# A change to a kernel

A Trainium2 kernel in Tile for eight cores. Each change is traced through the code before it is run; then its result is given, and at the end why.

## The inputs

From the reference program:

~~~python
kernel_name = 'mk_seq_postln_d1_jaxref_r8_b1ae79'
_drawn_inputs = setup_float32
def setup_float32(seed: int=0):
    np.random.seed(seed)
    _w = jnp.asarray
    def _L0_attn_setup():
        import jax, jax.numpy as jnp
        import numpy as np
        D_MODEL = 256
        N_HEAD = 16
        HEAD_DIM = D_MODEL // N_HEAD
        SCALE = 1.0 / HEAD_DIM ** 0.5
        key = jax.random.key(0)
        kx, kq, kk, kv, ko = jax.random.split(key, 5)
        std = 1.0 / np.sqrt(D_MODEL)
        return {'x': jax.random.normal(kx, (2, 256, D_MODEL), dtype=jnp.float32), 'w_q': jax.random.normal(kq, (D_MODEL, D_MODEL), dtype=jnp.float32) * std, 'w_k': jax.random.normal(kk, (D_MODEL, D_MODEL), dtype=jnp.float32) * std, 'w_v': jax.random.normal(kv, (D_MODEL, D_MODEL), dtype=jnp.float32) * std, 'w_o': jax.random.normal(ko, (D_MODEL, D_MODEL), dtype=jnp.float32) * std}
    _L0_attn_in = _L0_attn_setup()
    def _L0_ffn_setup():
        import math
        import jax, jax.numpy as jnp
        import numpy as np
        NUM_EXPERTS = 8
        TOP_K = 2
        CAP_FACTOR = 1.25
        D_MODEL = 256
        D_HIDDEN = 1024
        B, S = (4, 256)
        key = jax.random.key(0)
        ks = jax.random.split(key, 6)
        x = jax.random.normal(ks[0], (B, S, D_MODEL), dtype=jnp.float32)
        gating_w = jax.random.normal(ks[1], (D_MODEL, NUM_EXPERTS), dtype=jnp.float32) * (1.0 / math.sqrt(D_MODEL))
        w1 = jax.random.normal(ks[2], (NUM_EXPERTS, D_MODEL, D_HIDDEN), dtype=jnp.float32) * (1.0 / math.sqrt(D_MODEL))
        b1 = jnp.zeros((NUM_EXPERTS, D_HIDDEN), dtype=jnp.float32)
        w2 = jax.random.normal(ks[3], (NUM_EXPERTS, D_HIDDEN, D_MODEL), dtype=jnp.float32) * (1.0 / math.sqrt(D_HIDDEN))
        b2 = jnp.zeros((NUM_EXPERTS, D_MODEL), dtype=jnp.float32)
        return {'x': x, 'gating_w': gating_w, 'w1': w1, 'b1': b1, 'w2': w2, 'b2': b2}
    _L0_ffn_in = _L0_ffn_setup()
    _d = {'L0_attn_x': _L0_attn_in['x'], 'L0_attn_w_q': _L0_attn_in['w_q'], 'L0_attn_w_k': _L0_attn_in['w_k'], 'L0_attn_w_v': _L0_attn_in['w_v'], 'L0_attn_w_o': _L0_attn_in['w_o'], 'L0_ffn_gating_w': _L0_ffn_in['gating_w'], 'L0_ffn_w1': _L0_ffn_in['w1'], 'L0_ffn_b1': _L0_ffn_in['b1'], 'L0_ffn_w2': _L0_ffn_in['w2'], 'L0_ffn_b2': _L0_ffn_in['b2']}
    _x0 = _d['L0_attn_x']
    _d['L0_attn_x'] = jax.random.normal(jax.random.fold_in(jax.random.key(0), 1), (16, 256, 256), dtype=_x0.dtype)
    del _x0
    return _d
def setup_float32(seed=0):
    import zlib
    import numpy as np
    out = dict(_drawn_inputs(seed))
    spreads = {'L0_ffn_b1': (0.0, 0.1), 'L0_ffn_b2': (0.0, 0.1)}
    factors = {}
    for name, (base, spread) in spreads.items():
        noise = np.random.default_rng([zlib.crc32(name.encode()), seed]).standard_normal(out[name].shape)
        drawn = base * np.exp(spread * noise) if base else spread * noise
        out[name] = jnp.asarray(drawn.astype(out[name].dtype))
    for name, factor in factors.items():
        out[name] = (out[name] * factor).astype(out[name].dtype)
    return out
def setup_inputs():
    return {k: jnp.asarray(v).astype(jnp.bfloat16) for k, v in setup_float32(0).items()}
~~~

## The kernel

This version passes the check below.

~~~python
import concourse.bass as bass
import concourse.tile as tile
from concourse import mybir
from concourse.libnrt import PhysicalAddress, get_dma_mask_from_physical, logical_to_physical_core_id
BF = mybir.dt.bfloat16
F32 = mybir.dt.float32
I32 = mybir.dt.int32
ACTF = mybir.ActivationFunctionType
OP = mybir.AluOpType
AX = mybir.AxisListType
NE = 8
SB = 96
CAP = 1280.0
def input_shard_spec():
    return {"L0_attn_x": (("core_a", "core_b", "hbm"), None, None)}
def kernel(tc, ins, outs):
    nc = tc.nc
    x_d = ins["L0_attn_x"][:, :, :].flatten_outer_dims()
    wq_d, wk_d, wv_d, wo_d = (ins["L0_attn_w_" + c] for c in "qkvo")
    gw_d = ins["L0_ffn_gating_w"]
    w1_d, b1_d, w2_d, b2_d = (ins["L0_ffn_" + c] for c in ("w1", "b1", "w2", "b2"))
    out_d = outs[0][:, :, :].flatten_outer_dims()
    from contextlib import ExitStack
    ctx = ExitStack()
    with ctx:
        cp = ctx.enter_context(tc.tile_pool(name="const", bufs=1))
        rp = ctx.enter_context(tc.tile_pool(name="rot", bufs=2))
        att = ExitStack()
        pa = att.enter_context(tc.psum_pool(name="ps_a", bufs=1))
        pools = {}
        def ct(name, shape, dt=BF):
            return cp.tile(shape, dt, name=name)
        x_tok = ct("x_tok", [128, 4, 256])
        xr = x_d.rearrange("(t p) d -> p t d", p=128)
        w_nat = {c: ct("wn_" + c, [128, 2, 256]) for c in "qkvo"}
        def wload(eng, c, d):
            eng.dma_start(out=w_nat[c][:], in_=d.rearrange("(t p) d -> p t d", p=128))
        nc.sync.dma_start(out=x_tok[:, 0:2], in_=xr[:, 0:2])
        wload(nc.scalar, "q", wq_d)
        wload(nc.sync, "k", wk_d)
        wload(nc.scalar, "v", wv_d)
        nc.sync.dma_start(out=x_tok[:, 2:4], in_=xr[:, 2:4])
        wload(nc.sync, "o", wo_d)
        gw_s = ct("gw_s", [128, 2, NE])
        nc.sync.dma_start(out=gw_s[:], in_=gw_d.rearrange("(k p) e -> p k e", p=128))
        b1_n = ct("b1_n", [64, 128])
        nc.sync.dma_start(out=b1_n[:], in_=b1_d.rearrange("e (m p) -> (e m) p", p=128))
        b2_s = ct("b2_s", [NE, 256])
        nc.sync.dma_start(out=b2_s[:], in_=b2_d[:, :])
        w1_s = [ct(f"w1_{e}", [128, 2, 1024]) for e in range(NE)]
        w2_s = [ct(f"w2_{e}", [128, 8, 256]) for e in range(NE)]
        for h in range(2):
            for e in range(4 * h, 4 * h + 4):
                nc.sync.dma_start(out=w1_s[e][:], in_=w1_d[e].rearrange("(k p) h -> p k h", p=128))
            for e in range(4 * h, 4 * h + 4):
                nc.sync.dma_start(out=w2_s[e][:], in_=w2_d[e].rearrange("(k p) d -> p k d", p=128))
            if h == 0:
                b2sel = ct("b2sel", [128, 6, 256])
                for e in range(NE):
                    r = 64 * (e % 2)
                    nc.sync.dma_start(out=b2sel[r:r + 64, e // 2, :], in_=b2_d[e:e + 1, :].to_broadcast([64, 256]))
                    r = 32 * (e % 4)
                    nc.sync.dma_start(out=b2sel[r:r + 32, 4 + e // 4, :], in_=b2_d[e:e + 1, :].to_broadcast([32, 256]))
        nc.scalar.preload_act_table_set("natural_log_exp_and_others")
        ident = ct("ident", [128, 128])
        nc.gpsimd.memset(ident[:], 1.0)
        nc.gpsimd.affine_select(out=ident[:], in_=ident[:], compare_op=OP.is_equal, fill=0.0, base=0,
                                pattern=[[-1, 128]], channel_multiplier=1)
        pmask = ct("pmask", [128, 2], F32)
        ptmp = ct("ptmp", [128, 8, 16], F32)
        nc.gpsimd.memset(ptmp[:], 0.25)
        nc.gpsimd.affine_select(out=ptmp[:], in_=ptmp[:], compare_op=OP.is_equal, fill=0.0, base=0,
                                pattern=[[-16, 8], [-1, 16]], channel_multiplier=1)
        for par in range(2):
            nc.vector.tensor_reduce(pmask[:, par:par + 1], ptmp[:].rearrange("p (j a) c -> p a j c", a=2)[:, par],
                                    AX.XY, OP.add)
        v1 = ct("v1", [128, 4, 16, 17])
        nc.gpsimd.memset(v1[:], 1.0)
        ones = ct("ones", [128, 128])
        nc.vector.memset(ones[:], 1.0)
        mean_m = ct("mean_m", [128, 128])
        nc.vector.memset(mean_m[:], 1.0 / 256)
        upper = ct("upper", [128, 128])
        nc.gpsimd.memset(upper[:], 1.0)
        nc.gpsimd.affine_select(out=upper[:], in_=upper[:], compare_op=OP.is_gt, fill=0.0, base=0,
                                pattern=[[1, 128]], channel_multiplier=-1)
        iota1 = ct("iota1", [128, SB])
        nc.gpsimd.iota(iota1[:], pattern=[[1, SB]], base=1, channel_multiplier=0, allow_small_or_imprecise_dtypes=True)
        tri = ct("tri", [128, 16], F32)
        nc.vector.memset(tri[:, 0:8], 1.0)
        nc.vector.memset(tri[:, 8:16], 0.0)
        eps_t = ct("eps_t", [128, 1], F32)
        nc.vector.memset(eps_t[:], 1e-5)
        xT = ct("xT", [128, 2, 2, 256])
        wT = {c: ct("wT_" + c, [128, 2, 256]) for c in "vo"}
        wqk = ct("wqk", [128, 2, 2, 2, 128])
        kT = ct("kT", [128, 2, 2, 256])
        qz = ct("qz", [128, 2, 2, 2, 256])
        o_tok = ct("o_tok", [128, 2, 2, 2, 128])
        oT = ct("oT", [128, 2, 2, 256])
        gwh = ct("gwh", [128, 2, NE])
        gwl = ct("gwl", [128, 2, NE])
        gwc = ct("gwc", [128, 2, NE], F32)
        g2 = ct("g2", [128, 2, NE])
        b1T = ct("b1T", [128, 64], F32)
        x1 = ct("x1", [128, 4, 256])
        lraw = ct("lraw", [128, 4, NE], F32)
        srt = ct("srt", [128, 4, NE], F32)
        mask = ct("mask", [128, 4, NE], F32)
        mask_b = ct("mask_b", [128, 4, NE])
        pm = ct("pm", [128, 4, NE], F32)
        pmx = ct("pmx", [128, 2, NE, SB])
        pos_s = ct("pos_s", [128, 4, NE], F32)
        Pa = ct("Pa", [128, 4, NE, 64])
        Pb = ct("Pb", [128, 4, NE, 32])
        wsl = ct("wsl", [128, 2, 6], F32)
        sel = ct("sel", [128, 6, NE], F32)
        nc.gpsimd.memset(sel[:], 0.0)
        for n in range(4):
            for j in range(2):
                nc.gpsimd.memset(sel[64 * j:64 * j + 64, n, 2 * n + j:2 * n + j + 1], 1.0)
        for n in range(2):
            for j in range(4):
                nc.gpsimd.memset(sel[32 * j:32 * j + 32, 4 + n, 4 * n + j:4 * n + j + 1], 1.0)
        weff = ct("weff", [128, 4, NE], F32)
        weff_b = ct("weff_b", [128, 4, NE])
        wT_s = ct("wT_s", [NE, 512])
        cnt_mine = ct("cnt_mine", [128, 3, NE], F32)
        nc.vector.memset(cnt_mine[:], 0.0)
        rz_all = ct("rz_all", [128, 2, 2, 2, 8], F32)
        cnt_all = ct("cnt_all", [128, 8, 3, NE], F32)
        mv = ct("mv", [128, 4, 2], F32)
        rstd = ct("rstd", [128, 4], F32)
        st6 = ct("st6", [128, 4, 6], F32)
        busy = {"a": 0.0, "d": 0.0}
        def dve(c):
            busy["d"] = max(busy["d"], busy["a"] - 1000) + c
            busy["a"] = max(busy["a"], busy["d"] - 2500)
        def pick(ca, cd):
            e = "a" if busy["a"] + ca <= busy["d"] + cd else "d"
            busy[e] += ca if e == "a" else cd
            lag = busy[e] - 2500
            for k in busy:
                busy[k] = max(busy[k], lag)
            return e
        def evac(*pairs, n):
            e = pick(len(pairs) * (51 + n / 1.2), len(pairs) * (65 + n / 0.96))
            for out, in_ in pairs:
                (nc.scalar.copy if e == "a" else nc.vector.tensor_copy)(out, in_)
        def evac_scale(*trips, n):
            e = pick(len(trips) * (144 + n / 1.2), len(trips) * (125 + n / 1.92))
            for out, in_, scale in trips:
                if e == "a":
                    nc.scalar.activation(out, in_, ACTF.Copy, scale=scale)
                else:
                    nc.vector.tensor_scalar(out, in_, scale, None, OP.mult)
        def evac_relu(*trips, n):
            e = pick(len(trips) * (144 + n / 1.2), len(trips) * (125 + n / 0.96))
            for out, in_, bias in trips:
                if e == "a":
                    nc.scalar.activation(out, in_, ACTF.Relu, bias=bias)
                else:
                    nc.vector.tensor_scalar(out, in_, bias, 0.0, OP.add, OP.max)
        def mt(shape, dt=F32):
            if "f" in pools:
                return pools["f"].tile(shape, dt, name="m", tag="m", bufs=2)
            return pa.tile(shape, dt, name="sc", tag="sc", bufs=6)
        def x_transpose(b, eng):
            pt = mt([128, 2, 256], BF)
            for k in range(2):
                for t in range(2):
                    nc.tensor.transpose(pt[:, k, t * 128:(t + 1) * 128], x_tok[:, 2 * b + t, k * 128:(k + 1) * 128], ident[:])
            eng(xT[:, b], pt[:])
        def w_transpose(c, eng):
            pt = mt([128, 2, 256], BF)
            for k in range(2):
                for et in range(2):
                    nc.tensor.transpose(pt[:, k, et * 128:(et + 1) * 128], w_nat[c][:, et, k * 128:(k + 1) * 128], ident[:])
            eng(wT[c][:], pt[:])
        def qk_transpose(et, act):
            if act:
                for i, c, eng in ((1, "q", nc.scalar.copy), (0, "k", nc.vector.tensor_copy)):
                    pt = mt([128, 2, 128], BF)
                    for k in range(2):
                        nc.tensor.transpose(pt[:, k, :], w_nat[c][:, et, k * 128:(k + 1) * 128], ident[:])
                    eng(wqk[:, et, i], pt[:])
            else:
                pt = mt([128, 2, 2, 128], BF)
                for i, c in enumerate("kq"):
                    for k in range(2):
                        nc.tensor.transpose(pt[:, i, k, :], w_nat[c][:, et, k * 128:(k + 1) * 128], ident[:])
                nc.vector.tensor_copy(wqk[:, et], pt[:])
        def qkproj(b, et, act):
            if act:
                pk = mt([128, 256])
                pq = mt([128, 256])
                pk, pq = pk[:], pq[:]
            else:
                p = mt([128, 2, 256])
                pk, pq = p[:, 0, :], p[:, 1, :]
            for i, o in ((1, pq), (0, pk)) if act else ((0, pk), (1, pq)):
                for k in range(2):
                    nc.tensor.matmul(o, wqk[:, et, i, k, :], xT[:, b, k, :], start=(k == 0), stop=(k == 1))
            (nc.scalar.copy if act else nc.vector.tensor_copy)(kT[:, b, et, :], pk)
            for par in range(2):
                nc.vector.tensor_scalar(qz[:, b, et, par, :], pq, pmask[:, par:par + 1], None, OP.mult)
        def vproj(b):
            p = mt([128, 2, 256])
            for t in range(2):
                for k in range(2):
                    nc.tensor.matmul(p[:, t, :], xT[:, b, k, t * 128:(t + 1) * 128], wT["v"][:, k, :],
                                     start=(k == 0), stop=(k == 1))
            nc.vector.tensor_copy(v1[:, 2 * b:2 * b + 2, :, 0:16], p[:].rearrange("p t (h c) -> p t h c", c=16))
        groups = [(b, et, kt) for b in range(2) for et in range(2) for kt in range(2)]
        pTs, ops = {}, {}
        def warm(out, n, w):
            for _ in range(n):
                nc.tensor.matmul(out[:, 0:w * 128], ones[:], ones[:].unsqueeze(1).to_broadcast([128, w, 128]),
                                 start=True, stop=True, skip_group_check=True)
        def S(g):
            b, et, kt = groups[g]
            scs = [mt([128, 512]) for _ in range(4)]
            if g == 0:
                warm(scs[0], 1, 4)
            for j in range(4):
                r = slice(32 * j, 32 * j + 32)
                nc.tensor.matmul(scs[j][:], kT[r, b, et, kt * 128:(kt + 1) * 128],
                                 qz[r, b, et, :, :].rearrange("p a q -> p (a q)"), start=True, stop=True)
            for j in range(4):
                pT = rp.tile([128, 2, 256], BF, name="pT", tag="pT", bufs=8)
                nc.scalar.activation(pT[:].rearrange("p a q -> p (a q)"), scs[j][:], ACTF.Exp)
                pTs[g, j] = pT
        def PV(g, j):
            b, et, kt = groups[g]
            if kt == 0 and j == 0:
                ops[b, et] = pa.tile([128, 2, 8, 32], F32, name="o", tag="o", bufs=2)
            o = ops[b, et]
            for par in range(2):
                hl = 2 * j + par
                for qt in range(2):
                    nc.tensor.matmul(o[:, qt, hl, 0:17], pTs[g, j][:, par, qt * 128:(qt + 1) * 128],
                                     v1[:, 2 * b + kt, 8 * et + hl, :],
                                     start=(kt == 0 and j == 0 and par == 0 and qt == 0),
                                     stop=(kt == 1 and j == 3 and par == 1 and qt == 1), skip_group_check=True)
        def keep(g, n):
            o = ops[groups[g][:2]]
            for _ in range(n):
                nc.tensor.matmul(o[:, :, :, 17:32].rearrange("p t h c -> p (t h) c"), ones[:],
                                 ones[:, 0:15].unsqueeze(1).to_broadcast([128, 16, 15]), start=False, stop=False,
                                 skip_group_check=True)
        def o_norm(b, et):
            o = ops[b, et]
            rz = rz_all[:, b, et]
            nc.vector.reciprocal(rz, o[:, :, :, 16])
            nc.vector.tensor_tensor(o_tok[:, b, et].rearrange("p t (h c) -> p t h c", c=16), o[:, :, :, 0:16],
                                    rz.unsqueeze(3).to_broadcast([128, 2, 8, 16]), OP.mult)
        oTp = {}
        def o_transpose(b, et):
            if et == 0 or b:
                oTp[b] = mt([128, 2, 256], BF)
            pt = oTp[b][:, et]
            for t in range(2):
                nc.tensor.transpose(pt[:, t * 128:(t + 1) * 128], o_tok[:, b, et, t, :], ident[:])
            if b == 0:
                nc.vector.tensor_copy(oT[:, b, et, :], pt)
            else:
                evac((oT[:, b, et, :], pt), n=128)
        def gate_prep():
            p = mt([128, NE])
            for k in range(2):
                nc.tensor.matmul(p[:], mean_m[:], gw_s[:, k, :], start=(k == 0), stop=(k == 1))
            for k in range(2):
                nc.vector.tensor_sub(gwc[:, k, :], gw_s[:, k, :], p[:])
            nc.vector.tensor_copy(gwh[:], gwc[:])
            nc.vector.tensor_sub(gwl[:], gwc[:], gwh[:])
        def gate_prep2():
            p = mt([128, 2, NE])
            for ei in range(2):
                n = 0
                for eo in range(2):
                    for w in (gwh, gwl):
                        nc.tensor.matmul(p[:, ei, :], w_nat["o"][:, eo, ei * 128:(ei + 1) * 128], w[:, eo, :],
                                         start=(n == 0), stop=(n == 3))
                        n += 1
            nc.vector.tensor_copy(g2[:], p[:])
        def b1_transpose():
            pt = mt([128, 64], BF)
            nc.tensor.transpose(pt[:], b1_n[:], ident[0:64, 0:64])
            nc.vector.tensor_copy(b1T[:], pt[:])
        smalls = {}
        def gating(b):
            T = slice(2 * b, 2 * b + 2)
            smalls[b] = mt([128, 5, NE])
            p = smalls[b][:, 0:2]
            for t in range(2):
                tt = slice(t * 128, (t + 1) * 128)
                seq = [(xT[:, b, k, tt], w[:, k, :]) for k in range(2) for w in (gwh, gwl)]
                seq += [(oT[:, b, et, tt], g2[:, et, :]) for et in range(2)]
                for i, (l, r) in enumerate(seq):
                    nc.tensor.matmul(p[:, t, :], l, r, start=(i == 0), stop=(i == len(seq) - 1))
            nc.vector.tensor_copy(lraw[:, T], p)
            for t in range(2 * b, 2 * b + 2):
                nc.vector.max(srt[:, t, :], lraw[:, t, :])
            nc.vector.tensor_tensor(mask[:, T], lraw[:, T], srt[:, T, 1:2].to_broadcast([128, 2, NE]), OP.is_ge)
            nc.vector.tensor_copy(mask_b[:, T], mask[:, T])
        rps = {}
        def wo_resid(b, pool=None):
            if "f" not in pools:
                r = pa.tile([128, 2, 256], F32, name="o", tag="o", bufs=2)
            else:
                r = pool.tile([128, 2, 256], F32, name="z", tag="z") if pool else mt([128, 2, 256])
            rps[b] = r
            for t in range(2):
                nc.tensor.matmul(r[:, t, :], ident[:], x_tok[:, 2 * b + t, :], start=True, stop=False)
                for et in range(2):
                    nc.tensor.matmul(r[:, t, :], oT[:, b, et, t * 128:(t + 1) * 128], wT["o"][:, et, :],
                                     start=False, stop=(et == 1))
        def ln1(b):
            r = rps[b]
            T = slice(2 * b, 2 * b + 2)
            for t in range(2):
                nc.vector.bn_stats(st6[:, 2 * b + t, :], r[:, t, :])
                nc.vector.bn_aggr(mv[:, 2 * b + t, :], st6[:, 2 * b + t, :])
            nc.scalar.activation(rstd[:, T], mv[:, T, 1], ACTF.Ln, bias=eps_t[:])
            nc.scalar.activation(rstd[:, T], rstd[:, T], ACTF.Exp, scale=-0.5)
        def ln1_apply(b):
            r = rps[b]
            for t in range(2):
                nc.vector.tensor_scalar(x1[:, 2 * b + t, :], r[:, t, :], mv[:, 2 * b + t, 0:1],
                                        rstd[:, 2 * b + t:2 * b + t + 1], OP.subtract, OP.mult)
        def positions(b):
            T = slice(2 * b, 2 * b + 2)
            p = smalls[b][:, 2:5]
            nc.tensor.matmul(p[:, 0:2, :], upper[:], mask_b[:, T, :], start=True, stop=False, skip_group_check=True)
            nc.tensor.matmul(p[:, 1, :], ones[:], mask_b[:, 2 * b, :], start=False, stop=False, skip_group_check=True)
            for i in range(2):
                nc.tensor.matmul(p[:, 2, :], ones[:], mask_b[:, 2 * b + i, :], start=False, stop=(i == 1),
                                 skip_group_check=True)
            nc.vector.tensor_copy(pos_s[:, T], p[:, 0:2, :])
            nc.vector.tensor_copy(cnt_mine[:, b], p[:, 2, :])
            nc.vector.scalar_tensor_tensor(pm[:, T], pos_s[:, T], 1.0, mask[:, T], OP.add, OP.mult)
            for t in range(2 * b, 2 * b + 2):
                if t % 2:
                    nc.gpsimd.tensor_copy(pmx[:, t // 2], pm[:, t].unsqueeze(2).to_broadcast([128, NE, SB]))
            dve(400)
        def onehot(b, ts=(0, 1)):
            for t in (2 * b + i for i in ts):
                for P, lo, hi in ((Pa, 0, 64), (Pb, 64, SB)):
                    n = hi - lo
                    nc.vector.tensor_tensor(P[:, t, :, :], iota1[:, lo:hi].unsqueeze(1).to_broadcast([128, NE, n]),
                                            pmx[:, b, :, lo:hi] if t % 2 else
                                            pm[:, t, :].unsqueeze(2).to_broadcast([128, NE, n]), OP.is_equal)
            dve(750 * len(ts))
        dl = ct("dl", [128, 4, NE], F32)
        zs = ct("zs", [128, 4], F32)
        z2 = ct("z2", [128, 4], F32)
        def gate_weights(b):
            T = slice(2 * b, 2 * b + 2)
            nc.vector.tensor_tensor(dl[:, T], lraw[:, T], srt[:, T, 0:1].to_broadcast([128, 2, NE]), OP.subtract)
            nc.vector.tensor_mul(dl[:, T], dl[:, T], rstd[:, T].unsqueeze(2).to_broadcast([128, 2, NE]))
            nc.scalar.activation(dl[:, T], dl[:, T], ACTF.Exp)
            nc.vector.tensor_reduce(zs[:, T], dl[:, T], AX.X, OP.add)
            nc.vector.tensor_mul(weff[:, T], dl[:, T], mask[:, T])
            nc.vector.tensor_reduce(z2[:, T], weff[:, T], AX.X, OP.add)
            nc.vector.scalar_tensor_tensor(z2[:, T], zs[:, T], 1e-8, z2[:, T], OP.mult, OP.add)
            nc.vector.reciprocal(z2[:, T], z2[:, T])
            nc.vector.tensor_mul(weff[:, T], weff[:, T], z2[:, T].unsqueeze(2).to_broadcast([128, 2, NE]))
        def flags():
            rz = rz_all[:].rearrange("p b e t h -> p (b e t h)")
            t1 = ct("fl1", [128, 64], F32)
            okm = ct("okm", [128, 1])
            nc.vector.tensor_scalar(t1[:], rz, 1e-30, None, OP.is_gt)
            nc.vector.scalar_tensor_tensor(t1[:], rz, 1e25, t1[:], OP.is_lt, OP.mult)
            nc.vector.tensor_reduce(okm[:], t1[:], AX.X, OP.min)
            p = mt([128, 1])
            nc.tensor.matmul(p[:], ones[:], okm[:], start=True, stop=True)
            nc.vector.tensor_scalar(cnt_mine[:, 2, 0:1], p[:], 127.5, None, OP.is_lt)
            cm = ct("cm", [128, 1], F32)
            nc.vector.tensor_reduce(cm[:], cnt_mine[:, 0:2, :], AX.XY, OP.max)
            nc.vector.tensor_scalar(cnt_mine[:, 2, 1:2], cm[:], SB + 0.5, None, OP.is_gt)
        bad = ct("bad", [1, 1], I32)
        def exchange():
            with tc.collective(replica_groups=[list(range(8))], shared_outs=[cnt_all[:]], sems=1) as cc:
                (recv,) = cc.sems
                inc = cc.remote_dma_broadcast_einops(cnt_all[:].rearrange("p r b e -> p r (b e)"),
                                                     cnt_mine[:].rearrange("p b e -> p (b e)"),
                                                     remote_sem=recv, repeat="R p f -> S p R f")
                cc.wait_inc(recv, inc, acquire=[cnt_all[:]])
        lt = ct("lt", [128, 8], F32)
        off = ct("off", [128, 2, NE], F32)
        def offsets(first=True):
            if first:
                nc.vector.tensor_reduce(bad[:], cnt_all[0:1, :, 2, 0:2], AX.XY, OP.max)
                nc.vector.tensor_copy(lt[:], tri[:, bass.ds(8 - pid, 8)])
            call = rp.tile([128, 8, NE], F32, name="call", tag="call")
            nc.vector.tensor_add(call[:], cnt_all[:, :, 0, :], cnt_all[:, :, 1, :])
            nc.vector.tensor_mul(call[:], call[:], lt[:].unsqueeze(2).to_broadcast([128, 8, NE]))
            nc.vector.tensor_reduce(off[:, 0, :], call[:].rearrange("p r e -> p e r"), AX.X, OP.add)
            nc.vector.tensor_add(off[:, 1, :], off[:, 0, :], cnt_mine[:, 0, :])
        gpos = ct("gpos", [128, 4, NE], F32)
        def weighted(b):
            T = slice(2 * b, 2 * b + 2)
            nc.vector.tensor_tensor(gpos[:, T], pos_s[:, T], off[:, b, :].unsqueeze(1).to_broadcast([128, 2, NE]), OP.add)
            nc.vector.scalar_tensor_tensor(weff[:, T], gpos[:, T], CAP, weff[:, T], OP.is_lt, OP.mult)
            nc.vector.tensor_copy(weff_b[:, T], weff[:, T])
            dve(300)
        def slot_weights(b):
            p = mt([128, 6, NE])
            for n in range(6):
                for t in range(2 * b, 2 * b + 2):
                    nc.tensor.matmul(p[:, n, :], onehot_cols(t, n), weff_b[:, t, :], start=(n == 0 and t % 2 == 0),
                                     stop=(n == 5 and t % 2 == 1), skip_group_check=True)
            tmp = rp.tile([128, 6, NE], F32, name="wtmp", tag="wtmp")
            nc.vector.tensor_tensor(tmp[:], p[:], sel[:], OP.mult)
            nc.vector.tensor_reduce(wsl[:, b, :], tmp[:], AX.X, OP.add)
            dve(250)
        def weff_transpose(b):
            pt = mt([NE, 256], BF)
            for t in range(2):
                nc.tensor.transpose(pt[:, t * 128:(t + 1) * 128], weff_b[:, 2 * b + t, :], ident[:])
            evac((wT_s[:, b * 256:(b + 1) * 256], pt[:]), n=256)
        def onehot_cols(t, n):
            if n < 4:
                return Pa[:, t, 2 * n:2 * n + 2, :].rearrange("p e s -> p (e s)")
            return Pb[:, t, 4 * (n - 4):4 * (n - 4) + 4, :].rearrange("p e s -> p (e s)")
        xg = {}
        def gather(b, part, eng=None, pre=0):
            if b not in xg:
                xg[b] = rp.tile([128, NE, 2, SB], BF, name="xg", tag="xg", bufs=2)
            if part == 1:
                src, out = (lambda t: Pb[:, t, :, :]), xg[b][:, :, :, 64:SB]
            else:
                es = slice(2 * part, 2 * part + 4)
                src, out = (lambda t: Pa[:, t, es, :]), xg[b][:, es, :, 0:64]
            gp = mt([128, 2, 256])
            warm(gp[:].rearrange("p m n -> p (m n)"), pre, 4)
            for m in range(2):
                for t in range(2 * b, 2 * b + 2):
                    nc.tensor.matmul(gp[:, m, :], x1[:, t, m * 128:(m + 1) * 128], src(t).rearrange("p e s -> p (e s)"),
                                     start=(t % 2 == 0), stop=(t % 2 == 1))
            s_ = 32 if part == 1 else 64
            gv = gp[:].rearrange("p m (e s) -> p e m s", s=s_)
            if eng:
                eng(out, gv)
            else:
                evac((out, gv), n=512)
        pid = nc.vector.partition_id()
        tc_order = ctx.enter_context(tc.manual_schedule(engines={mybir.EngineType.PE}))
        wt = mt([128, 512])
        warm(wt, 23, 1)
        x_transpose(0, nc.vector.tensor_copy)
        warm(wt, 2, 1)
        qk_transpose(0, True)
        warm(wt, 6, 1)
        qkproj(0, 0, True)
        w_transpose("v", nc.vector.tensor_copy)
        x_transpose(1, nc.vector.tensor_copy)
        gate_prep()
        dve_order = tc.manual_schedule(engines={mybir.EngineType.DVE})
        fill = {
            (0, 0): [gate_prep2],
            (0, 1): [lambda: qkproj(1, 0, False)],
            (0, 2): [lambda: keep(0, 2)],
            (1, 0): [lambda: w_transpose("o", nc.vector.tensor_copy)],
            (1, 2): [lambda: vproj(1)],
            (1, 3): [lambda: o_norm(0, 0)],
            (2, 0): [lambda: qkproj(1, 1, False)],
            (2, 2): [lambda: keep(2, 1)],
            (3, 0): [lambda: o_transpose(0, 0)],
            (3, 1): [lambda: keep(3, 1)],
            (3, 2): [lambda: keep(3, 2)],
            (3, 3): [lambda: o_norm(0, 1)],
            (4, 0): [lambda: o_transpose(0, 1), lambda: keep(4, 1)],
            (4, 1): [lambda: keep(4, 1)],
            (4, 2): [dve_order.__enter__, lambda: gating(0), lambda: wo_resid(0), lambda: ln1(0)],
            (5, 1): [lambda: positions(0), lambda: onehot(0, (0,)), lambda: ln1_apply(0), lambda: onehot(0, (1,)),
                     lambda: dve_order.__exit__(None, None, None), lambda: keep(5, 4)],
            (5, 2): [lambda: keep(5, 3)],
            (5, 3): [lambda: o_norm(1, 0)],
            (6, 0): [b1_transpose, lambda: gate_weights(0)],
            (6, 1): [lambda: keep(6, 1)],
            (6, 2): [lambda: keep(6, 2)],
            (6, 3): [lambda: keep(6, 2), lambda: gather(0, 0, nc.vector.tensor_copy)],
            (7, 1): [lambda: gather(0, 1, nc.scalar.copy)],
            (7, 3): [lambda: o_norm(1, 1)],
        }
        S(0)
        qk_transpose(1, False)
        vproj(0)
        qkproj(0, 1, False)
        for g in range(8):
            if g + 1 < 8:
                S(g + 1)
            for j in range(4):
                PV(g, j)
                for f in fill.get((g, j), []):
                    f()
        att.close()
        pf = ctx.enter_context(tc.psum_pool(name="ps_f", bufs=1, reuse_waits="tile"))
        pools["f"] = pf
        hT, oa, pT_w = {}, {}, {}
        def layer1(b, e):
            for mq in range(2):
                hp = pf.tile([128, 4, 128], F32, name="h", tag="h", bufs=3)
                for i in range(4):
                    m = 4 * mq + i
                    for k in range(2):
                        nc.tensor.matmul(hp[:, i, 0:SB], w1_s[e][:, k, m * 128:(m + 1) * 128], xg[b][:, e, k, :],
                                         start=(k == 0), stop=(k == 1))
                ht = rp.tile([128, 4, SB], BF, name="hT", tag="hT", bufs=24)
                evac_relu(*[(ht[:, i, :], hp[:, i, 0:SB], b1T[:, e * 8 + 4 * mq + i:e * 8 + 4 * mq + i + 1]) for i in range(4)],
                          n=SB)
                hT[b, e, mq] = ht
        def layer2(b, n, es, s0, w):
            op = pf.tile([128, 256], F32, name="o", tag="o", bufs=2)
            for k in range(8):
                for j, e in enumerate(es):
                    nc.tensor.matmul(op[w * j:w * j + w, :], hT[b, e, k // 4][:, k % 4, s0:s0 + w], w2_s[e][:, k, :],
                                     start=(k == 0), stop=(k == 7), tile_position=(0, w * j))
            oa[b, n] = rp.tile([128, 256], BF, name="oa", tag="oa", bufs=8)
            nc.vector.tensor_tensor(oa[b, n][:], op[:], b2sel[:, n, :], OP.add)
            dve(330)
        def ptrans(b, n):
            pt = mt([128, 2, 2, 128], BF)
            for i in range(2):
                for t in range(2):
                    nc.tensor.transpose(pt[:, i, t, :], onehot_cols(2 * b + t, n + i), ident[:])
            tl = rp.tile([128, 2, 2, 128], BF, name="pTw", tag="pTw", bufs=6)
            evac_scale(*[(tl[:, i], pt[:, i], wsl[:, b, n + i:n + i + 1]) for i in range(2)], n=256)
            for i in range(2):
                pT_w[b, n + i] = tl[:, i]
        zt = {}
        def combine(b, tiles, first, last):
            if first and b == 0:
                z = pf.tile([128, 2, 256], F32, name="z", tag="z")
                zt[b] = [z[:, 0, :], z[:, 1, :]]
            elif first:
                zt[b] = [pf.tile([128, 256], F32, name=n, tag=n, bufs=k)[:] for n, k in (("z", 1), ("h", 3))]
            for t in range(2):
                z = zt[b][t]
                if first:
                    nc.tensor.matmul(z, ident[:], x1[:, 2 * b + t, :], start=(b == 1 or t == 0), stop=False,
                                     skip_group_check=True)
                for n in tiles:
                    nc.tensor.matmul(z, pT_w[b, n][:, t, :], oa[b, n][:], start=False,
                                     stop=(last and n == tiles[-1]), skip_group_check=True)
        y = ct("y", [128, 4, 256])
        st2 = ct("st2", [128, 4, 6], F32)
        mv2 = ct("mv2", [128, 4, 2], F32)
        rs2 = ct("rs2", [128, 4], F32)
        every = ct("every", [128, 4, 8, 256])
        nc.gpsimd.memset(every[:], 0.0)
        def ln2(b, z=None):
            z = z or zt[b]
            for t in range(2):
                g = 2 * b + t
                nc.vector.bn_stats(st2[:, g, :], z[t])
                nc.vector.bn_aggr(mv2[:, g, :], st2[:, g, :])
                nc.scalar.activation(rs2[:, g:g + 1], mv2[:, g, 1:2], ACTF.Ln, bias=eps_t[:])
                nc.scalar.activation(rs2[:, g:g + 1], rs2[:, g:g + 1], ACTF.Exp, scale=-0.5)
            for t in range(2):
                g = 2 * b + t
                nc.vector.tensor_scalar(y[:, g, :], z[t], mv2[:, g, 0:1], rs2[:, g:g + 1], OP.subtract, OP.mult)
        def send(b):
            with tc.collective(replica_groups=[list(range(8))], shared_outs=[every[:, 2 * b:2 * b + 2]], sems=2) as cc:
                for t in range(2):
                    inc = cc.remote_dma_broadcast_einops(every[:, 2 * b + t], y[:, 2 * b + t, :], remote_sem=cc.sems[t],
                                                         repeat="R p f -> S p R f")
                    cc.wait_inc(cc.sems[t], inc, acquire=[every[:, 2 * b + t]])
            write_out([(t, slice(0, 128), 0) for t in range(2 * b, 2 * b + 2)], [nc.sync])
        pieces = {0: [(0, slice(0, 128), 0), (1, slice(0, 128), 1)],
                  1: [(2 + h // 2, slice(64 * (h % 2), 64 * (h % 2) + 64), 2 + h) for h in range(4)]}
        def send_to_first(cc, b):
            for arm in tc.SwitchCoreId([mybir.EngineType.Pool], n=128):
                rank = arm.logical % 8
                chip = [logical_to_physical_core_id(arm.logical - rank + r, arm.node_id_4) for r in range(8)]
                masks = [get_dma_mask_from_physical(c, chip[0]) for c in chip]
                for t, ps, i in pieces[b] if rank else ():
                    cc.remote_dma(every[ps, t, rank, :], y[ps, t, :], remote_sem=cc.sems[i],
                                  pid=PhysicalAddress.from_phys(chip[0]).pnc, routing_id=arm.pa.rid,
                                  dma_engine_mask=masks[rank])
                if rank == 0:
                    cc.wait_entry_barrier(synchronizes=[every[:, 2 * b:2 * b + 2]])
                    for t, ps, i in pieces[b]:
                        cc.wait_inc(cc.sems[i], sum(bin(m).count("1") for m in masks[1:]), acquire=[every[ps, t]])
            for t in range(2 * b, 2 * b + 2):
                nc.sync.dma_start(out=out_v[t, :, 0], in_=y[:, t, :])
            write_out(pieces[b], [nc.sync, nc.scalar] if b else [nc.sync], 1)
        out_v = out_d.rearrange("(r t p) d -> t p r d", t=4, p=128)
        def write_out(parts, engs, first=0):
            for n, (t, ps, _) in enumerate(parts):
                engs[n % len(engs)].dma_start(out=out_v[t, ps, first:], in_=every[ps, t, first:])
        busy["a"] = 0.0
        busy["d"] = 1500.0
        PAIRS = [(0, (0, 1), 0, 64), (1, (2, 3), 0, 64), (2, (4, 5), 0, 64), (3, (6, 7), 0, 64)]
        Q = [(4, (0, 1, 2, 3), 64, 32), (5, (4, 5, 6, 7), 64, 32)]
        gather(0, 2)
        layer1(0, 0)
        o_transpose(1, 0)
        layer1(0, 1)
        o_transpose(1, 1)
        layer1(0, 2)
        gating(1)
        dve(600)
        layer2(0, *PAIRS[0])
        layer1(0, 3)
        wo_resid(1, pf)
        positions(1)
        flags()
        ln1(1)
        ln1_apply(1)
        dve(2200)
        layer1(0, 4)
        layer2(0, *PAIRS[1])
        onehot(1)
        exchange()
        gate_weights(1)
        dve(700)
        layer1(0, 5)
        layer2(0, *Q[0])
        layer1(0, 6)
        gather(1, 0)
        layer2(0, *PAIRS[2])
        gather(1, 1)
        layer1(0, 7)
        gather(1, 2)
        layer2(0, *PAIRS[3])
        layer1(1, 0)
        offsets()
        dve(500)
        weighted(0)
        layer2(0, *Q[1])
        layer1(1, 1)
        slot_weights(0)
        layer1(1, 2)
        ptrans(0, 0)
        layer2(1, *PAIRS[0])
        ptrans(0, 2)
        layer1(1, 3)
        ptrans(0, 4)
        layer2(1, *PAIRS[1])
        combine(0, (0, 1, 4, 2, 3, 5), True, True)
        layer1(1, 4)
        ln2(0)
        dve(1700)
        weighted(1)
        fast = ExitStack()
        cc = fast.enter_context(tc.collective(replica_groups=[list(range(8))], shared_outs=[every[:]], sems=7))
        passed = cc.remote_sem_update_broadcast(cc.sems[6]).ins
        cc.wait_inc(cc.sems[6], passed.remote_sem_inc(), acquire=[every[:]])
        send_to_first(cc, 0)
        layer2(1, *Q[0])
        layer1(1, 5)
        slot_weights(1)
        layer1(1, 6)
        ptrans(1, 0)
        layer2(1, *PAIRS[2])
        ptrans(1, 2)
        ptrans(1, 4)
        layer1(1, 7)
        combine(1, (0, 1, 4), True, False)
        layer2(1, *PAIRS[3])
        combine(1, (2,), False, False)
        layer2(1, *Q[1])
        combine(1, (3,), False, False)
        combine(1, (5,), False, True)
        with tc.manual_schedule(engines={mybir.EngineType.DVE, mybir.EngineType.Activation}):
            ln2(1)
        send_to_first(cc, 1)
        fast.close()
        def redo():
            for b in range(2):
                for et in range(2):
                    for qt in range(2):
                        for hl in range(8):
                            j, par = hl // 2, hl % 2
                            r = slice(32 * j, 32 * j + 32)
                            sp = mt([128, 256])
                            nc.tensor.matmul(sp[:], qz[r, b, et, par, qt * 128:(qt + 1) * 128], kT[r, b, et, :],
                                             start=True, stop=True)
                            m = rp.tile([128, 1], F32, name="fm", tag="fm")
                            z = rp.tile([128, 1], F32, name="fz", tag="fz")
                            nc.vector.tensor_reduce(m[:], sp[:], AX.X, OP.max)
                            nc.vector.tensor_scalar(m[:], m[:], -1.0, None, OP.mult)
                            pb = rp.tile([128, 256], BF, name="fp", tag="fp")
                            nc.scalar.activation(pb[:], sp[:], ACTF.Exp, bias=m[:])
                            pt = mt([128, 2, 128], BF)
                            for kt in range(2):
                                nc.tensor.transpose(pt[:, kt, :], pb[:, kt * 128:(kt + 1) * 128], ident[:])
                            pts = rp.tile([128, 2, 128], BF, name="fpt", tag="fpt")
                            nc.vector.tensor_copy(pts[:], pt[:])
                            o = mt([128, 17])
                            for kt in range(2):
                                nc.tensor.matmul(o[:], pts[:, kt, :], v1[:, 2 * b + kt, 8 * et + hl, :],
                                                 start=(kt == 0), stop=(kt == 1))
                            nc.vector.reciprocal(z[:], o[:, 16:17])
                            nc.vector.tensor_scalar(o_tok[:, b, et, qt, hl * 16:hl * 16 + 16], o[:, 0:16], z[:], None, OP.mult)
            for b in range(2):
                for et in range(2):
                    o_transpose(b, et)
                gating(b)
                positions(b)
                wo_resid(b)
                ln1(b)
                ln1_apply(b)
                gate_weights(b)
            exchange()
            offsets(first=False)
            x1T = rp.tile([128, 2, 4, 128], BF, name="x1T", tag="x1T", bufs=1)
            zacc = rp.tile([128, 4, 256], F32, name="zacc", tag="zacc", bufs=1)
            hD = rp.tile([128, 8, 512], BF, name="hD", tag="hD", bufs=1)
            for b in range(2):
                weighted(b)
                weff_transpose(b)
                for k in range(2):
                    pt = mt([128, 2, 128], BF)
                    for t in range(2):
                        nc.tensor.transpose(pt[:, t, :], x1[:, 2 * b + t, k * 128:(k + 1) * 128], ident[:])
                    nc.vector.tensor_copy(x1T[:, k, 2 * b:2 * b + 2, :], pt[:])
                for t in range(2 * b, 2 * b + 2):
                    p = mt([128, 256])
                    nc.tensor.matmul(p[:], ident[:], x1[:, t, :], start=True, stop=False)
                    nc.tensor.matmul(p[:], wT_s[:, t * 128:(t + 1) * 128], b2_s[:], start=False, stop=True)
                    nc.vector.tensor_copy(zacc[:, t, :], p[:])
            for e in range(NE):
                for m in range(8):
                    p = mt([128, 512])
                    for k in range(2):
                        nc.tensor.matmul(p[:], w1_s[e][:, k, m * 128:(m + 1) * 128], x1T[:, k].rearrange("p t n -> p (t n)"),
                                         start=(k == 0), stop=(k == 1))
                    nc.scalar.activation(hD[:, m, :], p[:], ACTF.Relu, bias=b1T[:, e * 8 + m:e * 8 + m + 1])
                for t in range(4):
                    p = mt([128, 256])
                    for k in range(8):
                        nc.tensor.matmul(p[:], hD[:, k, t * 128:(t + 1) * 128], w2_s[e][:, k, :], start=(k == 0), stop=(k == 7))
                    nc.vector.scalar_tensor_tensor(zacc[:, t, :], p[:], weff[:, t, e:e + 1], zacc[:, t, :], OP.mult, OP.add)
            for b in range(2):
                ln2(b, [zacc[:, 2 * b + t, :] for t in range(2)])
                send(b)
        rerun = nc.values_load(bad[0:1, 0:1], min_val=0, max_val=1)
        with tc.If(rerun != 0):
            redo()
~~~

## The check

Each version is built for the chip and then run in the instruction-level simulator with its race detector on. The run must end, and the outputs must be finite and agree with the reference within bounds. A version can fail by a data race, a semaphore race, a deadlock, NaN or inf, wrong values, a read of memory that it has not written, or a refusal by the build. The simulator fills memory that was never written with NaN and refuses most reads of bytes that still belong to an earlier tile. Tile gives a tile its slot at its first write; tiles of one tag take their slots in the order in which the code first writes them, while other ready work may be reordered; a deadlock over slots is found when the kernel is built.

## Change 1, to the kernel above

~~~diff
--- before.py
+++ after.py
@@ -476,12 +476,10 @@
             (5, 1): [lambda: positions(0), lambda: onehot(0, (0,)), lambda: ln1_apply(0), lambda: onehot(0, (1,)),
                      lambda: dve_order.__exit__(None, None, None), lambda: keep(5, 4)],
             (5, 2): [lambda: keep(5, 3)],
-            (5, 3): [lambda: o_norm(1, 0)],
-            (6, 0): [b1_transpose, lambda: gate_weights(0)],
-            (6, 1): [lambda: keep(6, 1)],
-            (6, 2): [lambda: keep(6, 2)],
-            (6, 3): [lambda: keep(6, 2), lambda: gather(0, 0, nc.vector.tensor_copy)],
-            (7, 1): [lambda: gather(0, 1, nc.scalar.copy)],
+            (6, 0): [lambda: gather(0, 0, nc.vector.tensor_copy)],
+            (6, 1): [lambda: gather(0, 1, nc.scalar.copy), b1_transpose],
+            (7, 0): [lambda: o_norm(1, 0)],
+            (7, 2): [lambda: keep(7, 1)],
             (7, 3): [lambda: o_norm(1, 1)],
         }
         S(0)
@@ -491,6 +489,8 @@
         for g in range(8):
             if g + 1 < 8:
                 S(g + 1)
+            if g == 6:
+                warm(mt([128, 512]), 5, 4)
             for j in range(4):
                 PV(g, j)
                 for f in fill.get((g, j), []):
~~~

### Trace

1. The hunks, in order.
 - Fill table: `o_norm(1, 0)` moves from (5,3) to (7,0). It touches `ops[1,0]` (tag "o", 2 PSUM banks), `rz_all` and `o_tok`.
 - Fill table: `b1_transpose` moves from (6,0) to (6,1), using tag "sc" and `b1T`.
 - Fill table: the call `gate_weights(0)` at (6,0) is deleted. It touches `dl`, `zs`, `z2` and `weff`, all at `[:, 0:2]`.
 - Fill table: `keep(6, 1)`, `keep(6, 2)` and another `keep(6, 2)` go; `keep(7, 1)` arrives at (7,2).
 - Fill table: `gather(0, 0)` moves from (6,3) to (6,0), and `gather(0, 1)` from (7,1) to (6,1). They touch tag "sc", `xg[0]`, `x1`, `Pa` and `Pb`.
 - Loop: at g == 6, `warm(mt([128, 512]), 5, 4)` is added, a new "sc" tile.

2. Tag "o", two slots. First writes in order: `ops[0,0]` at PV(0,0), `ops[0,1]` at PV(2,0), `ops[1,0]` at PV(4,0), the residual `r` at (4,2), `ops[1,1]` at PV(6,0). Can the last one wait for ever, now that `o_norm(1, 0)` is written after it? `r` is last read by `ln1_apply(0)` at (5,1), so its slot frees before g = 6. If the slot of `ops[1,0]` were wanted instead, its reader `o_norm(1, 0)` needs only matmuls through PV(5,3). By then `dve_order` has been left at (5,1), so DVE is not pinned to code order. There is no cycle.

3. Does `ops[1,0]` stay intact until (7,0)? The PV calls of g = 6 and 7 use key (1,1), a different live tile in another bank. The later reader of `o_tok[:, 1, 0]` is `o_transpose(1, 0)` after the loop, so its producer still precedes it in the code.

4. The added warm block. `mt` gives a [128,512] fp32 tile: 2048 bytes, one bank. Each of the five matmuls writes `out[:, 0:512]` with `start=True`, from bf16 `ones` set early; N = 512 is legal. Tag "sc" has six slots. S(7) takes four, the warm tile one, and `gather(0, 0)` another. The four score tiles free through ACT `Exp`, which depends on earlier PE work; the warm tile has no reader and frees after its own matmuls. `smalls[0]` is last used by `positions(0)` at (5,1). PE order therefore never waits on a later PE instruction.

5. The moved gathers. `gather(0, 0)` reads `x1[:, 0:2]` and `Pa[:, 0:2, 0:4]`; `gather(0, 1)` reads `Pb[:, 0:2]`. `ln1_apply(0)` and both `onehot(0, ...)` calls at (5,1) write these, ahead of (6,0). The `xg[0]` tile is first written at (6,0), and its readers in `layer1(0, e)` come after the loop. These reads are covered.

6. `keep(7, 1)` writes columns 17:32 of `ops[1,1]` with `start=False`. The group's first matmul at PV(6,0) cleared the bank's bits, and `o_norm(1, 1)` reads only columns 0:17. The Trainium skill's PSUM page says a matmul without `first_mm` overwrites where the bit is clear; this one addresses only columns 17:32 and, without `first_mm`, clears no bits, so columns 0:17 are unaffected. `b1T` is read first by `layer1(0, 0)`, after (6,1).

7. The deleted call. Who now writes `weff[:, 0:2]`? The tile is `weff = ct("weff", [128, 4, NE], F32)`, with no memset. Its writers are `gate_weights(b)` and `weighted(b)`. The main path keeps only `gate_weights(1)`, where T = slice(2, 4) and nothing outside columns 2:4 is written. The `gate_weights(b)` in `redo()` is inside `tc.If(rerun != 0)`, traced after all of the main path.

8. Is `weff[:, 0:2]` read before any write? After `offsets()` comes `weighted(0)`, with T = slice(0, 2): `scalar_tensor_tensor(weff[:, T], gpos[:, T], CAP, weff[:, T], OP.is_lt, OP.mult)`. Its second tensor input is `weff[:, 0:2]`: 2 × 8 fp32, 64 bytes in each of 128 partitions, never written. `gate_weights(1)` has given the tile its slot, so the read has an address, but those bytes hold the NaN fill. Multiplying by 0 or 1 would keep NaN.

9. Would the value matter? `weff_b[:, 0:2]` takes it, then `slot_weights(0)` multiplies it into `wsl[:, 0, :]`, `ptrans(0, ...)` scales by that, and `combine(0, ...)` adds the product into z. Without a refusal at the read, NaN reaches `y` for batch 0.

10. Weighing. Slots, banks and the moved gathers hold. The deletion leaves DVE reading unwritten SBUF on every schedule and every core, before `ln2(0)` or any output. The first fault met should be this read in `weighted(0)`; NaN in later values is its consequence and the nearest alternative label.

Verdict before the run: it reads memory that it has not written, or goes out of bounds (chance of passing: 2 in 100).

### Result

The version read memory that it had not written, or went out of bounds.

~~~text
concourse.bass_interp.WorkerFailure: Worker process crashed during simulation: 3 (exit code 1), 4 (exit code 1), 6 (exit code 1), 7 (exit code 1)
Worker 3 raised RuntimeError: Attempt to read data for sbuf tensor weff_237 (id: 66) accessed memory that's uninitialized
(The other workers' errors are in this exception's `raised`, and on stderr.)
~~~

## Trying a fix

Steps 7 and 8 found this fault. The message names sbuf tensor `weff_237`, the tile `weff`; `weighted(0)` reads its `[:, 0:2]`, and the deleted `gate_weights(0)` was the only main-path writer ahead of it. A repair must supply that call after `ln1(0)` and before `weighted(0)`.

~~~diff
--- before.py
+++ after.py
@@ -478,5 +478,5 @@
             (5, 2): [lambda: keep(5, 3)],
             (6, 0): [lambda: gather(0, 0, nc.vector.tensor_copy)],
-            (6, 1): [lambda: gather(0, 1, nc.scalar.copy), b1_transpose],
+            (6, 1): [lambda: gather(0, 1, nc.scalar.copy), b1_transpose, lambda: gate_weights(0)],
             (7, 0): [lambda: o_norm(1, 0)],
             (7, 2): [lambda: keep(7, 1)],
~~~

At (6, 1) `lraw`, `srt`, `mask` and `rstd` for columns 0:2 have all been written at (4, 2), so `gate_weights(0)` fills `weff[:, 0:2]` before `weighted(0)` reads it. The call takes no PSUM tile and leaves the PE order alone, so the count of tag "sc" is unchanged. The moved gathers, the later `o_norm(1, 0)` and the added warm block stay. What remains is a second fault in those, hidden until now; step 2 to step 6 make one unlikely. Chance of passing: 88 in 100.

The patched version passed the check.

The run confirms that the version passes with `gate_weights(0)` back in the fill table at (6, 1); it was not run on a chip. It cures the fault, since `weff[:, 0:2]` is filled from real data again. It gives up the call's removal from the loop; just before `gate_weights(1)` would also do by the code. The moved gathers, the later `o_norm(1, 0)` and the warm block passed together, none tested alone.

## Why change 1 failed

`weighted(b)` updates `weff` in place, so its slice must already hold the gate weights. The tile gets no memset, and `gate_weights(b)` supplies only the slice of its own b. Before the change, the call at (6, 0) protected batch 0.

A chip would be harmed (not run): by the code, `weff_b`, then `slot_weights(0)` and `ptrans`, scale the expert outputs of half of each core's tokens by values made from whatever bytes SBUF held.

The trace in hindsight. The forecast before the run was right. Steps 7 and 8 decided it: the surviving writers of `weff` were compared with the half that is read. The recount holds: 2 × 8 fp32 is 64 bytes per partition.

Step 9 followed the NaN onward in case the read was not refused; the result shows the read itself refused.

The slot order of step 2, the tag count of step 4 and the gather inputs of step 5 hold against the code, and the patched version keeps all three arrangements and passes.

To carry over. When a rescheduling edit drops a call from a table of deferred work, list every buffer slice the call wrote and find another writer of that same slice before its first reader, above all where the reader updates the buffer in place.
